# A change to a kernel

A Trainium2 kernel in raw Bass. Each change is traced through the code before it is run; then its result is given, and at the end why.

## The inputs

From the reference program:

~~~python
kernel_name = 'mk_conv_preact_d2_conv_nhwc32_3b29c3'
_drawn_inputs = setup_inputs
def setup_inputs(seed: int = 0):
    np.random.seed(seed)
    _w = jnp.asarray
    def _rec_inputs():
        import jax
        import jax.numpy as jnp
        _gk = jax.random.key(seed)
        x = -7.109e-05 + 0.9999 * jax.random.normal(jax.random.fold_in(_gk, 1), (8, 512, 512, 32), jnp.float32)
        return x
    x = _rec_inputs()
    def _L0_conv_setup():
        import jax, jax.numpy as jnp
        import numpy as np
        B, H, Wd, C = (8, 512, 512, 32)
        MODES = 32
        key = jax.random.key(seed)
        k1, k2 = jax.random.split(key)
        x = jax.random.normal(k1, (B, H, Wd, C), dtype=jnp.float32)
        scale = (2.0 / (C + C)) ** 0.5
        W = jax.random.normal(k2, (MODES, MODES, C, C), dtype=jnp.float32) * scale
        return {'x': x, 'W': W}
    _L0_conv_all = _L0_conv_setup()
    _L0_conv_in = {k: v for k, v in _L0_conv_all.items() if k in ('W', )}
    del _L0_conv_all
    def _L1_conv_setup():
        import jax, jax.numpy as jnp
        import numpy as np
        from jax import lax
        K = 5
        PAD = K - 1
        PAD_L = PAD // 2
        PAD_R = PAD - PAD_L
        def _mvcnn_down(inputs, w, b):
            kernel = jnp.transpose(w[:, :, 0, :], (1, 0, 2))
            def conv_row(x):
                return lax.conv_general_dilated(x, kernel, window_strides=(1,), padding=[(PAD_L, PAD_R)], dimension_numbers=('NWC', 'WIO', 'NWC'))
            rows = jnp.transpose(inputs, (1, 0, 2, 3))
            def step(carry, row):
                x = row + carry
                r = jax.nn.relu(conv_row(x) + b)
                return (r, r)
            init = jnp.zeros_like(rows[0])
            _, out_rows = lax.scan(step, init, rows)
            return jnp.transpose(out_rows, (1, 0, 2, 3))
        key = jax.random.key(seed)
        k1, k2 = jax.random.split(key)
        B, H, W, C = (16, 256, 256, 32)
        inputs = jax.random.normal(k1, (B, H, W, C), dtype=jnp.float32)
        w = jax.random.normal(k2, (C, K, 1, C), dtype=jnp.float32) * 0.05
        b = jnp.zeros((C,), dtype=jnp.float32)
        return {'inputs': inputs, 'w': w, 'b': b}
    _L1_conv_all = _L1_conv_setup()
    _L1_conv_in = {k: v for k, v in _L1_conv_all.items() if k in ('w', 'b', )}
    del _L1_conv_all
    return {
        "x": x,
        "L0_conv_W": _L0_conv_in["W"],
        "L1_conv_w": _L1_conv_in["w"],
        "L1_conv_b": _L1_conv_in["b"],
    }
def setup_inputs(seed=0):
    import zlib
    import numpy as np
    out = dict(_drawn_inputs(seed))
    spreads = {'L1_conv_b': (0.0, 0.1)}
    factors = {}
    for name, (base, spread) in spreads.items():
        noise = np.random.default_rng([zlib.crc32(name.encode()), seed]).standard_normal(out[name].shape)
        drawn = base * np.exp(spread * noise) if base else spread * noise
        out[name] = jnp.asarray(drawn.astype(out[name].dtype))
    for name, factor in factors.items():
        out[name] = (out[name] * factor).astype(out[name].dtype)
    return out
~~~

## The kernel

This version passes the check below. Parts that the changes do not touch are left out, as marked.

~~~python
from contextlib import ExitStack
import concourse.bass as bass
import numpy as np
from concourse import mybir
F32 = mybir.dt.float32
F32R = mybir.dt.float32r
ALU = mybir.AluOpType
ACT = mybir.ActivationFunctionType
AX = mybir.AxisListType
P = 128
BANK = 512
M = 32
GN_EPS = 1e-5
def table_layout(H):
    sizes = [("dft_h", H // P * 64), ("dft_w", 2 * 4 * 64), ("idft_h", H), ("idft_w", 4 * P),
             ("ident", P), ("ones", P), ("dc", P), ("cross", P), ("power", P), ("power0", P),
             ("same_group16", 16), ("same_group32", 32)]
    at, cols = 0, {}
    for name, n in sizes:
        cols[name] = (at, n)
        at += n
    return cols, at
def tables(H, W):
    cols, total = table_layout(H)
    out = np.zeros((P, total))
    def put(name, rows, values):
        at, n = cols[name]
        out[rows, at:at + n] = values.reshape(values.shape[0], n)
# ... lines 29 to 37 left out
    N = H * W
# ... lines 39 to 51 left out
    put("cross", rows, np.tile(2 * twice / N, 2)[:, None] * wide)
    put("power", rows, np.tile(np.where(k == 0, 0.5, 2.0) / N, 2)[:, None] * wide)
# ... lines 54 to 60 left out
def conv_preact_pair(nc, x, spec_w, conv_w, conv_b, tab, out):
    B, H, W, C = x.shape
    assert (B, W, C) == (8, 512, 32) and H % P == 0
    HH = H // P
    G = 2
    BG = B // G
    ROW = W * C
    TW = 32
    TILES = W // 2 // TW
    TILE = 2 * TW * C
    SQ_ACT = 10
    SQ_DVE = 16 - SQ_ACT
    CH = 4
    CHUNKS = H // CH
    V_DVE = C // 4
    V_ACT = C - V_DVE
    V_PART = B * CH * C // 4
    STEPS = 16
    N2 = float(2 * H * W)
    x_tiles = x.rearrange("b (hh p) (half i w) c -> b i hh p half (w c)", p=P, half=2, i=TILES)
    x_rows = x.rearrange("b h (j q) c -> b j h (q c)", q=4)
    out_rows = out.rearrange("b h (j q) c -> b j h (q c)", q=4)
    X_dram = nc.dram_tensor("modes_in", (B, 64, C, M), F32, kind="Internal").ap()
    O_dram = nc.dram_tensor("modes_out", (2 * B, M, M, C), F32, kind="Internal").ap()
    V_dram = nc.dram_tensor("row_spectra", (CHUNKS, 64, B, CH * C), F32, kind="Internal").ap()
    ctx = ExitStack()
    with ctx:
        def sb(name, cols):
            return ctx.enter_context(nc.sbuf_tensor(name, [P, cols], F32))
        def sem(name):
            return ctx.enter_context(nc.semaphore(name))
        cols, total = table_layout(H)
        T = sb("tables", total)
        def table(name, lo=0, hi=P):
            at, n = cols[name]
            return T[lo:hi, at:at + n]
        KB = 256
        arena = sb("arena", 164 * KB)
        def region(kb, size_kb):
            return arena[:, kb * KB:(kb + size_kb) * KB]
        tile = [region(32 * s, 8 * HH).rearrange("p (hh n) -> p hh n", hh=HH) for s in range(2)]
        Z = region(64, 32).rearrange("p (c w) -> p c w", c=C)
        ZT = region(96, 16).rearrange("p (c k) -> p c k", c=C)
        X = region(128, 32).rearrange("p (b n) -> p b n", b=B)
        sq = sb("sq", B * TILES * 16)
        SQ = TILE * HH // 16
# ... lines 107 to 110 left out
        XC = region(112, 16).rearrange("p (r n) -> p r n", r=2 * B)
        O = region(96, 32).rearrange("p (b n) -> p b n", b=B)
        LV = [region(64 + 16 * s, 16).rearrange("p (m d) -> p m d", d=C) for s in range(2)]
        VH = H // 2
        VS = [region(32 * s, H // 16).rearrange("p (h d) -> p h d", d=C) for s in range(2)]
# ... lines 116 to 119 left out
        Vc = [region(128 + 4 * s, 4) for s in range(2)]
# ... lines 121 to 123 left out
        V_parts = [ctx.enter_context(nc.sbuf_tensor(f"V_parts{s}", [P, G * BANK], F32R)) for s in range(2)]
        W_parts = [ctx.enter_context(nc.sbuf_tensor(f"W_parts{s}", [P, 4 * P], F32R)) for s in range(2)]
        conv = sb("conv_w", 4 * 64).rearrange("p (m n) -> p m n", m=4)
        bias, neg_bias = sb("bias", 1), sb("neg_bias", 1)
        small = sb("small", 16 * B).rearrange("p (n b) -> p n b", b=B)
# ... lines 129 to 131 left out
        ps = [ctx.enter_context(nc.psum_tensor(f"ps{i}", [P, BANK], F32)) for i in range(8)]
# ... lines 133 to 137 left out
        rowdft_done, z_copied = sem("rowdft_done"), sem("z_copied")
        zt_done, zt_copied = sem("zt_done"), sem("zt_copied")
        coldft_done, x_copied, x_stored = sem("coldft_done"), sem("x_copied"), sem("x_stored")
        xc_in, xc_scaled = sem("xc_in"), sem("xc_scaled")
        dve_step, sums_ready, sums_done = sem("dve_step"), sem("sums_ready"), sem("sums_done")
        var_ready, root_done = sem("var_ready"), sem("root_done")
        mix_done, o_copied, o_stored = sem("mix_done"), sem("o_copied"), sem("o_stored")
        o_in, lv_zero, lv_signed = sem("o_in"), sem("lv_zero"), sem("lv_signed")
        lv_in = [sem(f"lv_in{s}") for s in range(2)]
        v_done, v_copied_act, v_copied_dve = sem("v_done"), sem("v_copied_act"), sem("v_copied_dve")
        v_stored = [sem(f"v_stored{s}") for s in range(2)]
        norm1_ready = sem("norm1_ready")
        xin_in = [sem(f"xin_in{s}") for s in range(2)]
        vc_in = [sem(f"vc_in{s}") for s in range(2)]
        w_high, w_low, v_high, v_low = sem("w_high"), sem("w_low"), sem("v_high"), sem("v_low")
        y_done, x1_done, t_done, gx_done = sem("y_done"), sem("x1_done"), sem("t_done"), sem("gx_done")
        u_done, conv_done, r_done, rt_done = sem("u_done"), sem("conv_done"), sem("r_done"), sem("rt_done")
        out_done = sem("out_done")
        stored = [sem(f"stored{s}") for s in range(4)]
        def wait(eng, s, value):
            if not isinstance(value, int) or value > 0:
                eng.wait_ge(s, value)
        XT_USE = 16 * HH
        block = ctx.enter_context(nc.Block())
        @block.sync
        def _(sp):
            sp.dma_start(T[:, :], tab).then_inc(tables_in, 16)
            def load_tiles(b, first):
                for i in range(TILES):
                    if not (first and i < 2):
                        sp.wait_ge(squared, 2 * TILES * b + 2 * (i - 1))
                        sp.wait_ge(z_copied, 2 * TILES * b + 2 * (i - 1))
                    for hh in range(HH):
                        dst = tile[i % 2][:, hh, :].rearrange("p (half n) -> p half n", half=2)
                        src = x_tiles[b, i, hh] if first else x_tiles[bass.ds(b, 1), i, hh, :, :, :][0]
                        sp.dma_start(dst, src).then_inc(tile_in[i % 2], 16)
            load_tiles(0, True)
            with sp.Fori(1, B) as b:
                load_tiles(b, False)
            sp.wait_ge(squared, 2 * (B * TILES - 1))
            sp.wait_ge(z_copied, 2 * (B * TILES - 1))
            for k in range(8):
                for q in range(4):
                    src = spec_w[:, 8 * q + k].rearrange("kx c d -> c kx d")
                    sp.dma_start(spec[32 * q:32 * q + 32, k * 1024:(k + 1) * 1024]
                                 .rearrange("c (kx d) -> c kx d", d=C), src).then_inc(spec_in[k], 16)
            for part in range(2):
                sp.wait_ge(o_copied, 8 * (part + 1))
                for q in range(4):
                    at = 8 * q + 4 * part
                    sp.dma_start(O_dram[:, at:at + 4].rearrange("r k m d -> r (k m d)"),
                                 O_part[32 * q:32 * q + 16, 4096 * part:4096 * (part + 1)]).then_inc(o_stored, 16)
            sp.wait_ge(o_stored, 128)
            sp.wait_ge(lv_zero, 1)
            def load_pair(i):
                for s in range(2):
                    b = 2 * i + s
                    src = O_dram[2 * b:2 * b + 2].rearrange("ri ky kx d -> ri kx ky d")
                    for part in range(2):
                        for ri in range(2):
                            rows = 64 * s + 32 * part
                            m = 64 * s + 32 * (ri ^ part)
                            sp.dma_start(LV[i % 2][rows:rows + 32, m:m + 32, :], src[ri]).then_inc(lv_in[i % 2], 16)
            load_pair(0)
            for ri in range(2):
                sp.dma_start(O[32 * ri:32 * ri + 32],
                             O_dram.rearrange("(b ri) ky kx d -> ri ky b (kx d)", ri=2)[ri]).then_inc(o_in, 16)
            load_pair(1)
            for n in range(8):
                i, half = n // 2, n % 2
                sp.wait_ge(v_copied_act, V_ACT * (n + 1))
                sp.wait_ge(v_copied_dve, V_DVE * (n + 1))
                for s in range(2):
                    dst = V_dram[VH // CH * half:VH // CH * (half + 1), :, 2 * i + s].rearrange("n k m -> k n m")
                    sp.dma_start(dst, VS[n % 2][64 * s:64 * s + 64].rearrange("k (n h) d -> k n (h d)", h=CH)
                                 ).then_inc(v_stored[n % 2], 16)
                if half and i < 2:
                    load_pair(i + 2)
            def load_spectra(c, slot):
                wait(sp, v_low, 4 * (c - 1))
                sp.wait_ge(sums_ready, 2)
                for part in range(2):
                    src = V_dram[bass.ds(c, 1)][0].rearrange("k b m -> k (b m)")
                    sp.dma_start(Vc[slot % 2][64 * part:64 * part + 64, :], src).then_inc(vc_in[slot % 2], 16)
            def load_rows(c, slot):
                wait(sp, x1_done, 8 * c - 8)
                sp.wait_ge(v_copied_act, V_ACT * 8)
                for b in range(B):
                    sp.dma_start(x_in[slot % 2][:, b], x_rows[b, :, bass.ds(CH * c, CH), :]
                                 ).then_inc(xin_in[slot % 2], 16)
            def store_chunk(c, c_slot):
                sp.wait_ge(out_done, 8 * c + 8)
                sp.wait_ge(norm1_ready, 1)
                for b in range(B):
                    sp.dma_start(out_rows[b, :, bass.ds(CH * c, CH), :], x1[c_slot][:, b]
                                 ).then_inc(stored[c_slot], 16)
            load_rows(0, 0)
            for s in range(2):
                sp.wait_ge(v_stored[s], 4 * 32)
            load_spectra(0, 0)
            load_spectra(1, 1)
            load_rows(1, 1)
            for c in range(2, 4):
                load_spectra(c, c)
                load_rows(c, c)
# ... lines 243 to 258 left out
        def _(pool):
            nc.gpsimd.memset(conv[:, :, :], 0.0).then_inc(conv_zero, 1)
            pool.wait_ge(conv_zero, 1)
            n = 0
            for m, (shift, first) in enumerate(((-4, 0), (0, 0), (0, 2), (4, 2))):
                for i in range(4):
                    for o in range(first, first + 2):
                        tap = i + shift - o + 2
                        if 0 <= tap < 5:
                            pool.dma_start(conv[32 * i:32 * i + 32, m, 32 * (o % 2):32 * (o % 2) + 32],
                                           conv_w[:, tap, 0, :]).then_inc(conv_in, 16)
                            n += 1
            assert n == 20
            for i in range(4):
                pool.dma_start(bias[32 * i:32 * i + 32, :], conv_b.rearrange("(c n) -> c n", n=1)).then_inc(bias_in, 16)
            def turn_modes(b):
                pool.wait_ge(x_copied, 2 * b + 2)
                pool.dma_start(X_dram[bass.ds(b, 1)].rearrange("b k c m -> k b (c m)"),
                               X[0:64, bass.ds(b, 1), :]).then_inc(x_stored, 16)
                pool.wait_ge(x_stored, 16 * b + 16)
                for q in range(4):
                    for ri in range(2):
                        src = X_dram[bass.ds(b, 1), 32 * ri + 8 * q:32 * ri + 8 * q + 8][0]
                        dst = XC[32 * q:32 * q + 32, bass.ds(2 * b + ri, 1), :].rearrange("c r (k m) -> c (r k) m", k=8)
                        pool.dma_start(dst, src.rearrange("k c m -> c k m")).then_inc(xc_in, 16)
            with pool.Fori(0, B) as b:
                turn_modes(b)
            pool.wait_ge(coldft_done, 4 * B)
            for s in range(2):
                nc.gpsimd.memset(LV[s][0:64, 64:128, :], 0.0)
                last = nc.gpsimd.memset(LV[s][64:128, 0:64, :], 0.0)
            last.then_inc(lv_zero, 1)
        @block.tensor
        def _(pe):
            pe.wait_ge(tables_in, 16)
            dft_h = table("dft_h").rearrange("p (hh k) -> p hh k", hh=HH)
            dft_w = table("dft_w").rearrange("p (s w k) -> p s w k", s=2, w=4)
            ident = table("ident")
            def row_dft(b, i):
                pe.wait_ge(tile_in[i % 2], XT_USE * (TILES // 2 * b + i // 2 + 1))
                for blk in range(2):
                    n = 2 * TILES * b + 2 * i + blk
                    wait(pe, z_copied, n - 3)
                    for hh in range(HH):
                        for half in range(2):
                            at = half * TW * C + blk * BANK
                            last = nc.tensor.matmul(ps[(2 * i + blk) % 4][64 * half:64 * half + 64, :],
                                                    dft_h[:, hh, :], tile[i % 2][:, hh, at:at + BANK],
                                                    start=(hh == 0), stop=(hh == HH - 1))
                    last.then_inc(rowdft_done, 1)
            def transpose_z(b, sub, m):
                if m == 0:
                    pe.wait_ge(z_copied, 16 * b + 8 * sub + 8)
                wait(pe, zt_copied, 16 * b + 8 * sub + m - 1)
                for c in range(4):
                    last = nc.tensor.transpose(ps[4 + m % 2][:, P * c:P * (c + 1)],
                                               Z[:, 4 * m + c, P * sub:P * (sub + 1)], ident)
                last.then_inc(zt_done, 1)
            def column_dft(b, sub, e):
                pe.wait_ge(zt_copied, 16 * b + 8 * sub + 4 * e + 4)
                if sub == 0:
                    wait(pe, x_copied, 2 * b + e - 1)
                for k in range(4):
                    half, cs = k // 2, k % 2
                    at = 64 * half + 32 * cs
                    last = nc.tensor.matmul(ps[6 + e][0:64, :], dft_w[:, cs, 2 * half + sub, :],
                                            ZT[:, 16 * e:16 * e + 16, at:at + 32],
                                            start=(sub == 0 and k == 0), stop=(sub == 1 and k == 3))
                last.then_inc(coldft_done, 1)
            def behind(b, i, first):
                if first and i < 4:
                    return
                if i == 0:
                    column_dft(b - 1, 0, 1)
                if i == 4 and not first:
                    column_dft(b - 1, 1, 1)
                prev, sub = (b - 1, 1) if i < 4 else (b, 0)
                for m in (2 * (i % 4), 2 * (i % 4) + 1):
                    transpose_z(prev, sub, m)
                if i % 4 == 2:
                    column_dft(prev, sub, 0)
            def forward(b, first):
                for i in range(TILES):
                    row_dft(b, i)
                    behind(b, i, first)
# ... lines 344 to 365 left out
                                                start=True, stop=True)
                last.then_inc(mix_done, 1)
            idft_h = table("idft_h")
            n = 0
            for i in range(4):
                pe.wait_ge(lv_signed, i + 1)
                for half in range(2):
                    for d in range(C):
                        if n % 4 == 3:
                            wait(pe, v_copied_dve, n // 4)
                        else:
                            wait(pe, v_copied_act, 3 * (n // 4 - 1) + n % 4 + 1)
                        nc.tensor.matmul(ps[n % 4][:, 0:VH], LV[i % 2][:, :, d],
                                         idft_h[:, VH * half:VH * (half + 1)],
                                         start=True, stop=True).then_inc(v_done, 1)
                        n += 1
            pe.wait_ge(sums_ready, 2)
            nc.tensor.matmul(ps[4][:, 0:C * B], table("cross", 0, 64), R1[0:64, :], start=True, stop=False)
            nc.tensor.matmul(ps[4][:, 0:C * B], table("power", 0, 64), R2[0:64, :], start=False, stop=False)
            nc.tensor.matmul(ps[4][:, 0:C * B], table("power0", 0, 64), R3[0:64, :], start=False, stop=True)
            nc.tensor.matmul(ps[5][:, 0:C * B], table("dc", 0, 64),
                             O[0:64, :, 0:C], start=True, stop=True).then_inc(sums_done, 1)
            def column_idft(n, c, slot, q, g):
                if q == 0 and g == 0:
                    pe.wait_ge(v_low, 4 * (c + 1))
                wait(pe, x1_done, 2 * (n - 1) + g + 1)
                for part in range(2):
                    last = nc.tensor.matmul(ps[g][:, :], W_parts[part][:, P * q:P * (q + 1)],
                                            V_parts[slot % 2][:, BANK * g:BANK * (g + 1)],
                                            start=(part == 0), stop=(part == 1))
                last.then_inc(y_done, 1)
            def transpose_x1(n, slot, q, k):
                wait(pe, gx_done, 2 * (n - 1) + k + 1)
                for h in range(CH):
                    last = nc.tensor.transpose(ps[2 + k][:, P * h:P * (h + 1)], x1[slot][:, 2 * q + k, h, :], ident)
                last.then_inc(t_done, 1)
            def convolve(t, g):
                pe.wait_ge(u_done, 2 * t + g + 1)
                wait(pe, r_done, 2 * (t - 1) + g + 1)
                bank = ps[4 + g]
                for m, shift in ((0, 0), (2, 1), (1, 1), (3, 2)):
                    half = m // 2
                    last = nc.tensor.matmul(bank[64 * half:64 * half + 64, :], conv[:, m, :],
                                            u[g][:, :, shift:shift + P], start=(m % 2 == 0) if half == 0 else (m == 2),
                                            stop=(m % 2 == 1))
                last.then_inc(conv_done, 1)
            def transpose_r(t, t_slot, g):
                pe.wait_ge(r_done, 2 * t + g + 1)
                wait(pe, out_done, 2 * (t - 1) + g + 1)
                for b in range(BG):
                    last = nc.tensor.transpose(ps[6 + g][:, P * b:P * (b + 1)],
                                               r[g][t_slot % 2][:, P * b:P * (b + 1)], ident)
                last.then_inc(rt_done, 1)
            def prep_t(n, s):
                slot, q = s // 4, s % 4
                if q == 0:
                    pe.wait_ge(x1_done, 2 * n + 8)
                for k in range(2):
                    transpose_x1(n, slot % 4, q, k)
            pe.wait_ge(w_low, 1)
            for n in range(9):
                for g in range(G):
                    column_idft(n, n // 4, n // 4, n % 4, g)
            for n in range(5):
                prep_t(n, n)
            def steps(it):
                known = isinstance(it, int)
                for s in range(STEPS):
                    t = STEPS * it + s
                    slot, q = (s + 9) // 4, (s + 9) % 4
                    for g in range(G):
                        convolve(t, g)
                        if g == 1:
                            transpose_r(t, s, 0)
                        elif not (known and t == 0):
                            transpose_r(t - 1, s - 1, 1)
                        if not (known and t + 9 >= H):
                            column_idft(t + 9, 4 * it + slot, slot, q, g)
                    if not (known and t + 5 >= H):
                        prep_t(t + 5, s + 5)
# ... lines 446 to 452 left out
        def _(act):
# ... lines 454 to 476 left out
            def evac(s, e):
                act.wait_ge(mix_done, e + s + 1)
                for q in range(4):
                    dst = O_part[32 * q:32 * q + 16, bass.ds(BANK * (e + s), BANK)]
                    last = nc.scalar.activation(dst, ps[4 * s + q][32 * q:32 * q + 16, :], ACT.Copy)
                last.then_inc(o_copied, 1)
            with act.Fori(0, 8) as it:
                for s in range(2):
                    evac(s, 2 * it)
            for n in range(8):
                if n >= 2:
                    act.wait_ge(v_stored[n % 2], 32 * (n // 2))
                for d in range(C):
                    if d % 4 == 3:
                        continue
                    act.wait_ge(v_done, C * n + d + 1)
                    nc.scalar.activation(VS[n % 2][:, :, d], ps[d % 4][:, 0:VH], ACT.Copy).then_inc(v_copied_act, 1)
            act.wait_ge(var_ready, 2)
            nc.scalar.activation(small[:, 9, :], small[:, 8, :], ACT.Sqrt).then_inc(root_done, 1)
            def relu(t, t_slot, g):
                if isinstance(t, int) and t == H - 1:
                    act.wait_ge(conv_done, 2 * t + g + 1)
                else:
                    act.wait_ge(u_done, 2 * t + g + 3)
                wait(act, rt_done, 2 * (t - 2) + g + 1)
                nc.scalar.activation(r[g][t_slot % 2], ps[4 + g][:, :], ACT.Relu, bias=bias[:, 0:1]).then_inc(r_done, 1)
            def normalise(n, s):
                slot, q = s // 4, s % 4
                if q == 0:
                    wait(act, u_done, 2 * n - 8)
                for k in range(2):
                    b = 2 * q + k
                    act.wait_ge(t_done, 2 * n + k + 1)
                    nc.scalar.activation(gx[slot % 2][:, b], ps[2 + k][:, :].rearrange("p (h j) -> p h j", h=CH),
                                         ACT.Identity, scale=small[:, 11, b:b + 1],
                                         bias=small[:, 13, b:b + 1]).then_inc(gx_done, 1)
            def spectra_high(c, slot, k):
                if k == 0:
                    wait(act, y_done, 8 * c - 8)
                    act.wait_ge(vc_in[slot % 2], 32 * (slot // 2 + 1) + 16 * (c - slot))
                part = slice(V_PART * k, V_PART * (k + 1))
                nc.scalar.activation(V_parts[slot % 2][:, part], Vc[slot % 2][:, part], ACT.Copy).then_inc(v_high, 1)
            act.wait_ge(norm1_ready, 1)
            act.wait_ge(bias_in, 64)
            for c in range(3):
                for k in range(4):
                    spectra_high(c, c, k)
            spectra_high(3, 3, 0)
            for n in range(5):
                normalise(n, n)
            def steps(it):
                known = isinstance(it, int)
                for s in range(STEPS):
                    t = STEPS * it + s
                    relu(t, s, 0)
                    relu(t, s, 1)
                    if not (known and t + 5 >= H):
                        normalise(t + 5, s + 5)
                    slot, k = (s + 13) // 4, (s + 13) % 4
                    if not (known and 4 * it + slot >= CHUNKS):
                        spectra_high(4 * it + slot, slot, k)
# ... lines 538 to 542 left out
        def _(dve):
            chain = [0]
            def link(ins):
                chain[0] += 1
                ins.then_inc(dve_step, 1)
                dve.wait_ge(dve_step, chain[0])
# ... lines 549 to 552 left out
            def copy_zt(b, sub, m):
                dve.wait_ge(zt_done, 16 * b + 8 * sub + m + 1)
                wait(dve, coldft_done, 4 * b + 2 * sub + m // 4 - 1)
                nc.vector.tensor_copy(ZT[:, 4 * m:4 * m + 4, :],
                                      ps[4 + m % 2][:, :].rearrange("p (c k) -> p c k", c=4)).then_inc(zt_copied, 1)
            def copy_modes(b, e):
                dve.wait_ge(coldft_done, 4 * b + e + 3)
                dst = X[0:64, bass.ds(b, 1), BANK * e:BANK * (e + 1)].rearrange("p b n -> p (b n)")
                nc.vector.tensor_copy(dst, ps[6 + e][0:64, :]).then_inc(x_copied, 1)
            def behind(b, i, first):
                if first and i < 4:
                    return
                prev, sub = (b - 1, 1) if i < 4 else (b, 0)
                for m in (2 * (i % 4), 2 * (i % 4) + 1):
                    copy_zt(prev, sub, m)
                if not first and i in (3, 5):
                    copy_modes(b - 1, (i - 3) // 2)
# ... lines 570 to 602 left out
            def group_sum(dst, bank, n, mask):
                v = masked[:, 0:B * n].rearrange("p (b g) -> p b g", b=B)
                m = table(mask).rearrange("p (b g) -> p b g", b=1).broadcast_to([P, B, n])
                link(nc.vector.tensor_tensor(v, bank[:, 0:B * n].rearrange("p (b g) -> p b g", b=B), m, ALU.mult))
                link(nc.vector.tensor_reduce(dst, v, AX.X, ALU.add))
            def variance(total, total_sq, mean, var, tmp):
                link(nc.vector.tensor_scalar(mean, total, 1.0 / N2, None, ALU.mult))
                link(nc.vector.tensor_tensor(tmp, mean, mean, ALU.mult))
                link(nc.vector.scalar_tensor_tensor(var, total_sq, 1.0 / N2, tmp, ALU.mult, ALU.subtract))
                nc.vector.tensor_scalar(var, var, 0.0, GN_EPS, ALU.max, ALU.add).then_inc(var_ready, 1)
            def reciprocal_root(var, root, tmp, dst):
                link(nc.vector.reciprocal(tmp, root))
                link(nc.vector.tensor_tensor(tmp, tmp, var, ALU.mult))
                link(nc.vector.tensor_tensor(tmp, tmp, root, ALU.add))
                link(nc.vector.tensor_scalar(tmp, tmp, 0.5, None, ALU.mult))
                link(nc.vector.reciprocal(dst, tmp))
            group_sum(small[:, 0, :], ps[0], 16, "same_group16")
            group_sum(small[:, 1, :], ps[1], 32, "same_group32")
            variance(small[:, 1, :], small[:, 0, :], small[:, 5, :], small[:, 2, :], small[:, 4, :])
            dve.wait_ge(root_done, 1)
            reciprocal_root(small[:, 2, :], small[:, 3, :], small[:, 4, :], small[:, 6, :])
            dve.wait_ge(xc_in, 16 * 8 * B)
            zero_mode = XC[0:32, :, 0].rearrange("p (b ri) -> p b ri", ri=2)[:, :, 0]
            link(nc.vector.scalar_tensor_tensor(zero_mode, small[0:32, 1, :], -0.5, zero_mode, ALU.mult, ALU.add))
            for b in range(B):
                ins = nc.vector.tensor_scalar(XC[:, 2 * b:2 * b + 2, :], XC[:, 2 * b:2 * b + 2, :],
                                              small[:, 6, b:b + 1], None, ALU.mult)
            ins.then_inc(xc_scaled, 1)
            def sign_pair(i):
                dve.wait_ge(lv_in[i % 2], 128 * (i // 2 + 1))
                for s in range(2):
                    v = LV[i % 2][64 * s + 32:64 * s + 64, 64 * s:64 * s + 32, :]
                    ins = nc.vector.tensor_scalar(v, v, -1.0, None, ALU.mult)
                ins.then_inc(lv_signed, 1)
            def image_sums(b, step):
                pr = prod[0:64, 0:C * M].rearrange("p (c m) -> p c m", m=M)
                o_t = O[0:64, b].rearrange("p (m c) -> p c m", c=C)
                cs = slice(C * b, C * (b + 1))
                if step == 0:
                    return nc.vector.tensor_tensor(pr, X[0:64, b].rearrange("p (c m) -> p c m", m=M), o_t, ALU.mult)
                if step == 1:
                    return nc.vector.tensor_reduce(R1[0:64, cs], pr, AX.X, ALU.add)
                if step == 2:
                    return nc.vector.tensor_tensor(pr, o_t, o_t, ALU.mult)
                nc.vector.tensor_copy(R3[0:64, cs], pr[:, :, 0])
                return nc.vector.tensor_reduce(R2[0:64, cs], pr, AX.X, ALU.add)
            sign_pair(0)
            sign_pair(1)
            dve.wait_ge(o_in, 32)
            for m in range(8):
                if m in (3, 5):
                    sign_pair(m // 2 + 1)
                if m >= 2:
                    dve.wait_ge(v_stored[m % 2], 32 * (m // 2))
                for d in range(3, C, 4):
                    dve.wait_ge(v_done, C * m + d + 1)
                    nc.vector.tensor_copy(VS[m % 2][:, :, d], ps[3][:, 0:VH]).then_inc(v_copied_dve, 1)
                    if d % 8 == 7:
                        ins = image_sums(m, d // 8)
                        if m < 7 or d < C - 1:
                            link(ins)
            ins.then_inc(sums_ready, 1)
            dve.wait_ge(sums_done, 2)
            group_sum(small[:, 7, :], ps[4], 32, "same_group32")
            link(nc.vector.tensor_tensor(small[:, 7, :], small[:, 7, :], small[:, 0, :], ALU.add))
            group_sum(small[:, 10, :], ps[5], 32, "same_group32")
            link(nc.vector.tensor_tensor(small[:, 10, :], small[:, 10, :], small[:, 1, :], ALU.add))
            variance(small[:, 10, :], small[:, 7, :], small[:, 12, :], small[:, 8, :], small[:, 4, :])
            dve.wait_ge(root_done, 2)
            reciprocal_root(small[:, 8, :], small[:, 9, :], small[:, 4, :], small[:, 11, :])
            link(nc.vector.tensor_tensor(small[:, 13, :], small[:, 12, :], small[:, 11, :], ALU.mult))
            link(nc.vector.tensor_scalar(small[:, 13, :], small[:, 13, :], -1.0, bias[:, 0:1], ALU.mult, ALU.add))
            for g in range(G):
                nc.vector.memset(u[g][:, :, 0:1], 0.0)
                ins = nc.vector.memset(u[g][:, :, 129:130], 0.0)
            ins.then_inc(norm1_ready, 1)
            def spectra_low(c, slot, k):
                dve.wait_ge(v_high, 4 * c + k + 1)
                part = slice(V_PART * k, V_PART * (k + 1))
                low = V_parts[slot % 2][64:128, part]
                nc.vector.tensor_tensor(low, Vc[slot % 2][64:128, part], low.bitcast(F32), ALU.subtract).then_inc(v_low, 1)
            def add_y(n, s, it, g):
                slot, q = s // 4, s % 4
                if q == 0 and g == 0:
                    dve.wait_ge(xin_in[slot % 2], 128 * (slot // 2 + 1) + 256 * it)
                    wait(dve, stored[slot % 4], 128 * (slot // 4) + 128 * it)
                dve.wait_ge(y_done, 2 * n + g + 1)
                src = x_in[slot % 2][:, BG * g:BG * (g + 1), :, C * q:C * (q + 1)]
                dst = x1[slot % 4][:, BG * g:BG * (g + 1), :, C * q:C * (q + 1)]
                y = ps[g][:, :].rearrange("p (b h c) -> p b h c", b=BG, h=CH)
                nc.vector.tensor_tensor(dst, y, src, ALU.add).then_inc(x1_done, 1)
            def next_u(t, s, g):
                slot, row = (s + 1) // 4, (s + 1) % 4
                dve.wait_ge(conv_done, 2 * t + g + 1)
                if row == 0:
                    dve.wait_ge(gx_done, 2 * (t + 1) + 4 * g + 4)
                nc.vector.scalar_tensor_tensor(
                    u[g][:, :, 1:129], ps[4 + g][:, :].rearrange("p (b j) -> p b j", b=BG), neg_bias[:, 0:1],
                    gx[slot % 2][:, BG * g:BG * (g + 1), row, :], ALU.max, ALU.add).then_inc(u_done, 1)
            def add_r(t, s, g):
                dve.wait_ge(rt_done, 2 * t + g + 1)
                v = x1[s // 4 % 4][:, BG * g:BG * (g + 1), s % 4, :]
                nc.vector.tensor_tensor(v, ps[6 + g][:, :].rearrange("p (b n) -> p b n", b=BG), v,
                                        ALU.add).then_inc(out_done, 1)
            for n in range(9):
                if n % 4 == 0:
                    for k in range(4):
                        spectra_low(n // 4, n // 4, k)
                for g in range(G):
                    add_y(n, n, 0, g)
            spectra_low(3, 3, 0)
# ... lines 714 to 717 left out
            def steps(it):
                known = isinstance(it, int)
                for s in range(STEPS):
                    t = STEPS * it + s
                    for g in range(G):
                        if not (known and t + 1 >= H):
                            next_u(t, s, g)
                        if g == 1:
                            add_r(t, s, 0)
                        elif not (known and t == 0):
                            add_r(t - 1, s + STEPS - 1, 1)
                        if not (known and t + 9 >= H):
                            add_y(t + 9, s + 9, it, g)
                    slot, k = (s + 13) // 4, (s + 13) % 4
                    if not (known and 4 * it + slot >= CHUNKS):
                        spectra_low(4 * it + slot, slot, k)
# ... lines 734 to 738 left out
_INS = ["x", "L0_conv_W", "L1_conv_w", "L1_conv_b"]
def kernel(**inputs):
# ... lines 741 to 748 left out
    for name, a in named + [("tables", tables(shape[1], shape[2]))]:
        arrays[f"in_{name}_dram"] = a
        args.append(nc.dram_tensor(f"in_{name}_dram", a.shape, _mybir.dt.from_np(a.dtype), kind="ExternalInput").ap())
    args.append(nc.dram_tensor("out_0_dram", shape, _mybir.dt.float32, kind="ExternalOutput").ap())
# ... lines 753 to 756 left out
~~~

## The check

Each version is built for the chip and then run in the instruction-level simulator with its race detector on. The run must end, and the outputs must be finite and agree with the reference within bounds. A version can fail by a data race, a semaphore race, a deadlock, NaN or inf, wrong values, a read of memory that it has not written, or a refusal by the build. The simulator fills memory that was never written with NaN and refuses most reads of bytes that still belong to an earlier tile.

## Change 1, to the kernel above

~~~diff
--- before.py
+++ after.py
@@ -76,6 +76,7 @@
     V_ACT = C - V_DVE
     V_PART = B * CH * C // 4
     STEPS = 16
+    SPECTRA = [(0, 0), (0, 1), (1, 0), (1, 1), (2, 0), (3, 0), (2, 1), (3, 1)]
     N2 = float(2 * H * W)
     x_tiles = x.rearrange("b (hh p) (half i w) c -> b i hh p half (w c)", p=P, half=2, i=TILES)
     x_rows = x.rearrange("b h (j q) c -> b j h (q c)", q=4)
@@ -138,6 +139,7 @@
         rowdft_done, z_copied = sem("rowdft_done"), sem("z_copied")
         zt_done, zt_copied = sem("zt_done"), sem("zt_copied")
         coldft_done, x_copied, x_stored = sem("coldft_done"), sem("x_copied"), sem("x_stored")
+        last_x_stored, last_xc_in = sem("last_x_stored"), sem("last_xc_in")
         xc_in, xc_scaled = sem("xc_in"), sem("xc_scaled")
         dve_step, sums_ready, sums_done = sem("dve_step"), sem("sums_ready"), sem("sums_done")
         var_ready, root_done = sem("var_ready"), sem("root_done")
@@ -158,6 +160,16 @@
             if not isinstance(value, int) or value > 0:
                 eng.wait_ge(s, value)
         XT_USE = 16 * HH
+        def turn_modes(eng, b, written, count, read):
+            eng.wait_ge(x_copied, 2 * b + 2)
+            eng.dma_start(X_dram[bass.ds(b, 1)].rearrange("b k c m -> k b (c m)"),
+                          X[0:64, bass.ds(b, 1), :]).then_inc(written, 16)
+            eng.wait_ge(written, 16 * count)
+            for q in range(4):
+                for ri in range(2):
+                    src = X_dram[bass.ds(b, 1), 32 * ri + 8 * q:32 * ri + 8 * q + 8][0]
+                    dst = XC[32 * q:32 * q + 32, bass.ds(2 * b + ri, 1), :].rearrange("c r (k m) -> c (r k) m", k=8)
+                    eng.dma_start(dst, src.rearrange("k c m -> c k m")).then_inc(read, 16)
         block = ctx.enter_context(nc.Block())
         @block.sync
         def _(sp):
@@ -181,6 +193,7 @@
                     src = spec_w[:, 8 * q + k].rearrange("kx c d -> c kx d")
                     sp.dma_start(spec[32 * q:32 * q + 32, k * 1024:(k + 1) * 1024]
                                  .rearrange("c (kx d) -> c kx d", d=C), src).then_inc(spec_in[k], 16)
+            turn_modes(sp, B - 1, last_x_stored, 1, last_xc_in)
             for part in range(2):
                 sp.wait_ge(o_copied, 8 * (part + 1))
                 for q in range(4):
@@ -203,16 +216,18 @@
                 sp.dma_start(O[32 * ri:32 * ri + 32],
                              O_dram.rearrange("(b ri) ky kx d -> ri ky b (kx d)", ri=2)[ri]).then_inc(o_in, 16)
             load_pair(1)
-            for n in range(8):
-                i, half = n // 2, n % 2
+            def store_row_spectra(n):
+                i, half = SPECTRA[n]
                 sp.wait_ge(v_copied_act, V_ACT * (n + 1))
                 sp.wait_ge(v_copied_dve, V_DVE * (n + 1))
                 for s in range(2):
                     dst = V_dram[VH // CH * half:VH // CH * (half + 1), :, 2 * i + s].rearrange("n k m -> k n m")
                     sp.dma_start(dst, VS[n % 2][64 * s:64 * s + 64].rearrange("k (n h) d -> k n (h d)", h=CH)
                                  ).then_inc(v_stored[n % 2], 16)
-                if half and i < 2:
-                    load_pair(i + 2)
+            for n in range(6):
+                store_row_spectra(n)
+                if n in (1, 3):
+                    load_pair(n // 2 + 2)
             def load_spectra(c, slot):
                 wait(sp, v_low, 4 * (c - 1))
                 sp.wait_ge(sums_ready, 2)
@@ -221,7 +236,6 @@
                     sp.dma_start(Vc[slot % 2][64 * part:64 * part + 64, :], src).then_inc(vc_in[slot % 2], 16)
             def load_rows(c, slot):
                 wait(sp, x1_done, 8 * c - 8)
-                sp.wait_ge(v_copied_act, V_ACT * 8)
                 for b in range(B):
                     sp.dma_start(x_in[slot % 2][:, b], x_rows[b, :, bass.ds(CH * c, CH), :]
                                  ).then_inc(xin_in[slot % 2], 16)
@@ -231,12 +245,16 @@
                 for b in range(B):
                     sp.dma_start(out_rows[b, :, bass.ds(CH * c, CH), :], x1[c_slot][:, b]
                                  ).then_inc(stored[c_slot], 16)
+            for s in range(2):
+                sp.wait_ge(v_stored[s], 3 * 32)
+            load_spectra(0, 0)
+            load_spectra(1, 1)
+            store_row_spectra(6)
             load_rows(0, 0)
+            store_row_spectra(7)
+            load_rows(1, 1)
             for s in range(2):
                 sp.wait_ge(v_stored[s], 4 * 32)
-            load_spectra(0, 0)
-            load_spectra(1, 1)
-            load_rows(1, 1)
             for c in range(2, 4):
                 load_spectra(c, c)
                 load_rows(c, c)
@@ -271,18 +289,8 @@
             assert n == 20
             for i in range(4):
                 pool.dma_start(bias[32 * i:32 * i + 32, :], conv_b.rearrange("(c n) -> c n", n=1)).then_inc(bias_in, 16)
-            def turn_modes(b):
-                pool.wait_ge(x_copied, 2 * b + 2)
-                pool.dma_start(X_dram[bass.ds(b, 1)].rearrange("b k c m -> k b (c m)"),
-                               X[0:64, bass.ds(b, 1), :]).then_inc(x_stored, 16)
-                pool.wait_ge(x_stored, 16 * b + 16)
-                for q in range(4):
-                    for ri in range(2):
-                        src = X_dram[bass.ds(b, 1), 32 * ri + 8 * q:32 * ri + 8 * q + 8][0]
-                        dst = XC[32 * q:32 * q + 32, bass.ds(2 * b + ri, 1), :].rearrange("c r (k m) -> c (r k) m", k=8)
-                        pool.dma_start(dst, src.rearrange("k c m -> c k m")).then_inc(xc_in, 16)
-            with pool.Fori(0, B) as b:
-                turn_modes(b)
+            with pool.Fori(0, B - 1) as b:
+                turn_modes(pool, b, x_stored, b + 1, xc_in)
             pool.wait_ge(coldft_done, 4 * B)
             for s in range(2):
                 nc.gpsimd.memset(LV[s][0:64, 64:128, :], 0.0)
@@ -366,25 +374,28 @@
                                                 start=True, stop=True)
                 last.then_inc(mix_done, 1)
             idft_h = table("idft_h")
-            n = 0
-            for i in range(4):
+            def row_idft(step):
+                i, half = SPECTRA[step]
                 pe.wait_ge(lv_signed, i + 1)
-                for half in range(2):
-                    for d in range(C):
-                        if n % 4 == 3:
-                            wait(pe, v_copied_dve, n // 4)
-                        else:
-                            wait(pe, v_copied_act, 3 * (n // 4 - 1) + n % 4 + 1)
-                        nc.tensor.matmul(ps[n % 4][:, 0:VH], LV[i % 2][:, :, d],
-                                         idft_h[:, VH * half:VH * (half + 1)],
-                                         start=True, stop=True).then_inc(v_done, 1)
-                        n += 1
+                for d in range(C):
+                    n = C * step + d
+                    if n % 4 == 3:
+                        wait(pe, v_copied_dve, n // 4)
+                    else:
+                        wait(pe, v_copied_act, 3 * (n // 4 - 1) + n % 4 + 1)
+                    nc.tensor.matmul(ps[n % 4][:, 0:VH], LV[i % 2][:, :, d],
+                                     idft_h[:, VH * half:VH * (half + 1)],
+                                     start=True, stop=True).then_inc(v_done, 1)
+            for step in range(5):
+                row_idft(step)
             pe.wait_ge(sums_ready, 2)
             nc.tensor.matmul(ps[4][:, 0:C * B], table("cross", 0, 64), R1[0:64, :], start=True, stop=False)
             nc.tensor.matmul(ps[4][:, 0:C * B], table("power", 0, 64), R2[0:64, :], start=False, stop=False)
             nc.tensor.matmul(ps[4][:, 0:C * B], table("power0", 0, 64), R3[0:64, :], start=False, stop=True)
             nc.tensor.matmul(ps[5][:, 0:C * B], table("dc", 0, 64),
                              O[0:64, :, 0:C], start=True, stop=True).then_inc(sums_done, 1)
+            for step in range(5, 8):
+                row_idft(step)
             def column_idft(n, c, slot, q, g):
                 if q == 0 and g == 0:
                     pe.wait_ge(v_low, 4 * (c + 1))
@@ -426,8 +437,8 @@
             for n in range(9):
                 for g in range(G):
                     column_idft(n, n // 4, n // 4, n % 4, g)
-            for n in range(5):
-                prep_t(n, n)
+                if n >= 4:
+                    prep_t(n - 4, n - 4)
             def steps(it):
                 known = isinstance(it, int)
                 for s in range(STEPS):
@@ -483,16 +494,27 @@
             with act.Fori(0, 8) as it:
                 for s in range(2):
                     evac(s, 2 * it)
+            def spectra_high(c, slot, k):
+                if k == 0:
+                    wait(act, y_done, 8 * c - 8)
+                    act.wait_ge(vc_in[slot % 2], 32 * (slot // 2 + 1) + 16 * (c - slot))
+                part = slice(V_PART * k, V_PART * (k + 1))
+                nc.scalar.activation(V_parts[slot % 2][:, part], Vc[slot % 2][:, part], ACT.Copy).then_inc(v_high, 1)
             for n in range(8):
                 if n >= 2:
                     act.wait_ge(v_stored[n % 2], 32 * (n // 2))
+                if n == 7:
+                    for c in range(2):
+                        for k in range(4):
+                            spectra_high(c, c, k)
                 for d in range(C):
+                    if n == 6 and d == C // 2:
+                        act.wait_ge(var_ready, 2)
+                        nc.scalar.activation(small[:, 9, :], small[:, 8, :], ACT.Sqrt).then_inc(root_done, 1)
                     if d % 4 == 3:
                         continue
                     act.wait_ge(v_done, C * n + d + 1)
                     nc.scalar.activation(VS[n % 2][:, :, d], ps[d % 4][:, 0:VH], ACT.Copy).then_inc(v_copied_act, 1)
-            act.wait_ge(var_ready, 2)
-            nc.scalar.activation(small[:, 9, :], small[:, 8, :], ACT.Sqrt).then_inc(root_done, 1)
             def relu(t, t_slot, g):
                 if isinstance(t, int) and t == H - 1:
                     act.wait_ge(conv_done, 2 * t + g + 1)
@@ -510,19 +532,13 @@
                     nc.scalar.activation(gx[slot % 2][:, b], ps[2 + k][:, :].rearrange("p (h j) -> p h j", h=CH),
                                          ACT.Identity, scale=small[:, 11, b:b + 1],
                                          bias=small[:, 13, b:b + 1]).then_inc(gx_done, 1)
-            def spectra_high(c, slot, k):
-                if k == 0:
-                    wait(act, y_done, 8 * c - 8)
-                    act.wait_ge(vc_in[slot % 2], 32 * (slot // 2 + 1) + 16 * (c - slot))
-                part = slice(V_PART * k, V_PART * (k + 1))
-                nc.scalar.activation(V_parts[slot % 2][:, part], Vc[slot % 2][:, part], ACT.Copy).then_inc(v_high, 1)
             act.wait_ge(norm1_ready, 1)
             act.wait_ge(bias_in, 64)
-            for c in range(3):
-                for k in range(4):
-                    spectra_high(c, c, k)
-            spectra_high(3, 3, 0)
+            for k in range(4):
+                spectra_high(2, 2, k)
             for n in range(5):
+                if n == 3:
+                    spectra_high(3, 3, 0)
                 normalise(n, n)
             def steps(it):
                 known = isinstance(it, int)
@@ -621,7 +637,8 @@
             variance(small[:, 1, :], small[:, 0, :], small[:, 5, :], small[:, 2, :], small[:, 4, :])
             dve.wait_ge(root_done, 1)
             reciprocal_root(small[:, 2, :], small[:, 3, :], small[:, 4, :], small[:, 6, :])
-            dve.wait_ge(xc_in, 16 * 8 * B)
+            dve.wait_ge(xc_in, 16 * 8 * (B - 1))
+            dve.wait_ge(last_xc_in, 16 * 8)
             zero_mode = XC[0:32, :, 0].rearrange("p (b ri) -> p b ri", ri=2)[:, :, 0]
             link(nc.vector.scalar_tensor_tensor(zero_mode, small[0:32, 1, :], -0.5, zero_mode, ALU.mult, ALU.add))
             for b in range(B):
@@ -649,25 +666,32 @@
             sign_pair(0)
             sign_pair(1)
             dve.wait_ge(o_in, 32)
-            for m in range(8):
-                if m in (3, 5):
-                    sign_pair(m // 2 + 1)
+            def copy_row_spectra(m, sums):
                 if m >= 2:
                     dve.wait_ge(v_stored[m % 2], 32 * (m // 2))
                 for d in range(3, C, 4):
                     dve.wait_ge(v_done, C * m + d + 1)
                     nc.vector.tensor_copy(VS[m % 2][:, :, d], ps[3][:, 0:VH]).then_inc(v_copied_dve, 1)
-                    if d % 8 == 7:
-                        ins = image_sums(m, d // 8)
-                        if m < 7 or d < C - 1:
+                    if sums:
+                        ins = image_sums(2 * m + d // 16, d // 4 % 4)
+                        if m == 3 and d == C - 1:
+                            ins.then_inc(sums_ready, 1)
+                        else:
                             link(ins)
-            ins.then_inc(sums_ready, 1)
+            for m in range(4):
+                if m == 3:
+                    sign_pair(2)
+                copy_row_spectra(m, True)
+            copy_row_spectra(4, False)
+            sign_pair(3)
+            copy_row_spectra(5, False)
             dve.wait_ge(sums_done, 2)
             group_sum(small[:, 7, :], ps[4], 32, "same_group32")
             link(nc.vector.tensor_tensor(small[:, 7, :], small[:, 7, :], small[:, 0, :], ALU.add))
             group_sum(small[:, 10, :], ps[5], 32, "same_group32")
             link(nc.vector.tensor_tensor(small[:, 10, :], small[:, 10, :], small[:, 1, :], ALU.add))
             variance(small[:, 10, :], small[:, 7, :], small[:, 12, :], small[:, 8, :], small[:, 4, :])
+            copy_row_spectra(6, False)
             dve.wait_ge(root_done, 2)
             reciprocal_root(small[:, 8, :], small[:, 9, :], small[:, 4, :], small[:, 11, :])
             link(nc.vector.tensor_tensor(small[:, 13, :], small[:, 12, :], small[:, 11, :], ALU.mult))
@@ -681,6 +705,10 @@
                 part = slice(V_PART * k, V_PART * (k + 1))
                 low = V_parts[slot % 2][64:128, part]
                 nc.vector.tensor_tensor(low, Vc[slot % 2][64:128, part], low.bitcast(F32), ALU.subtract).then_inc(v_low, 1)
+            for c in range(2):
+                for k in range(4):
+                    spectra_low(c, c, k)
+            copy_row_spectra(7, False)
             def add_y(n, s, it, g):
                 slot, q = s // 4, s % 4
                 if q == 0 and g == 0:
@@ -705,9 +733,12 @@
                 nc.vector.tensor_tensor(v, ps[6 + g][:, :].rearrange("p (b n) -> p b n", b=BG), v,
                                         ALU.add).then_inc(out_done, 1)
             for n in range(9):
-                if n % 4 == 0:
+                if n == 0:
+                    dve.wait_ge(v_stored[0], 4 * 32)
+                if n == 8:
+                    dve.wait_ge(v_stored[1], 4 * 32)
                     for k in range(4):
-                        spectra_low(n // 4, n // 4, k)
+                        spectra_low(2, 2, k)
                 for g in range(G):
                     add_y(n, n, 0, g)
             spectra_low(3, 3, 0)
~~~

### Trace

1. Hunks in diff order.
- `SPECTRA`: a new order of (pair, half) for the eight row-inverse steps.
- Semaphores `last_x_stored` and `last_xc_in`. `turn_modes` takes an engine, and image 7 moves from pool to sync.
- sync: `store_row_spectra(n)` by table, six stores, then spectra loads 0 and 1, store 6, `load_rows(0, 0)`, store 7, `load_rows(1, 1)`. `load_rows` loses `sp.wait_ge(v_copied_act, V_ACT * 8)`.
- pool: the loop runs to B - 1.
- PE: `row_idft` 0 to 4, the sums matmuls (ps[4], ps[5]), `row_idft` 5 to 7. `prep_t` is interleaved from n = 4.
- ACT: the second Sqrt moves into step 6. `spectra_high` for chunks 0 and 1 moves ahead of step 7's copies, and chunk 3's first part moves later.
- DVE: waits on both xc semaphores, all image sums in steps 0 to 3, step 6 after `variance`, `spectra_low` 0 and 1 before step 7, and `v_stored` waits in the `add_y` prologue.

2. Image 7 on sync. `turn_modes(sp, B - 1, last_x_stored, 1, last_xc_in)` waits `x_copied` 16, stores, waits 16 on its own semaphore, then makes eight loads: 8*16 = 128. DVE waits `xc_in` 16*8*7 = 896 and `last_xc_in` 128. Pool's last count is 16*7 = 112 on `x_stored`, matching `b + 1`. Two issuers, two semaphores, disjoint XC rows 14 and 15: this closes. XC (112 to 128 KB) misses ZT (96 to 112 KB).

3. LV slots. Do `load_pair(2)` and `load_pair(3)` overwrite a pair in use? They are issued after stores 1 and 3, which wait for copies of steps 0 to 1 and 0 to 3, so pairs 0 and 1 have been consumed. `sign_pair(2)` before m = 3 waits `lv_in[0]` 256; `sign_pair(3)` after m = 4 waits `lv_in[1]` 256. PE step 4 needs `lv_signed` 3 and step 5 needs 4. Pair 2 stays in LV[0] for steps 4 and 6, pair 3 in LV[1] for steps 5 and 7. Closed.

4. Image sums. For m = 0, d = 3, 7, 11, 15 gives steps 0, 1, 2, 3 of image 0; d = 19 to 31 gives image 1. m = 3, d = 31 gives image 7 step 3 and increments `sums_ready`. All earlier ones go through `link`. PE's wait for 2 comes after step 4, whose matmuls need only copies that DVE can make, so no cycle. Vc slots lie on X images 0 and 1; `load_spectra` waits `sums_ready` 2, after the last read of X.

5. Are chunks 0 and 1 complete in DRAM? Each half has 256/4 = 64 chunks, so both are in half 0. Half 0 is stored at steps 0, 2, 4, 5. Sync waits 96 on each `v_stored` when exactly three steps per parity have been issued, so each is full. Steps 6 and 7 write half 1 only. The counts close this.

6. Deadlock around the Sqrt. ACT at n = 6, d = 16 waits `var_ready` 2; DVE raises it before `copy_row_spectra(6)`. DVE waits `root_done` 2 after step 6, and ACT has then issued it. At n = 7 ACT waits `vc_in[0]` 32 and `vc_in[1]` 32, which sync issued before store 6. DVE's `spectra_low` needs `v_high` 1 to 8, raised before step 7's copies, so copy 7 follows. No cycle appears.

7. `x_in` and x1 addresses are in left-out lines. The printed order has `load_rows(0, 0)` behind 7 steps of copies and `load_rows(1, 1)` behind 8, with `add_y` waiting for `v_stored[0]` 128 and, at n = 8, `v_stored[1]` 128. Nothing printed contradicts it.

8. Moving `spectra_high` and `spectra_low` ahead of step 7 changes what `v_low` implies. Which waits stood on it? In `column_idft` the first call has `pe.wait_ge(v_low, 4 * (c + 1))`, that is 4, then `wait(pe, x1_done, 2 * (n - 1) + g + 1)`, which is -1 for n = 0, g = 0 and 0 for g = 1: both skipped. It then writes `ps[g][:, :]`, banks ps[0] and ps[1].

Those are also row-inverse banks: `ps[n % 4][:, 0:VH]`. ACT reads ps[0], ps[1] and ps[2]; DVE reads ps[3]. Before the change, ACT made every `v_copied_act` copy before any `spectra_high`, so `v_low` 4 followed all ACT copies through `v_high`. Now `v_low` reaches 8 before either engine copies step 7.

9. Does another PE wait cover it? Step 7's last group has n = 252 to 255. n = 252 waits `v_copied_act` 3*62 + 1 = 187, the copy of d = 24. n = 253 waits 188, n = 254 waits 189, n = 255 waits `v_copied_dve` 63, the copy of d = 27. No PE wait asks for 190 (d = 28 from ps[0]) or 191 (d = 29 from ps[1]).

Next come `pe.wait_ge(w_low, 1)` and `column_idft(0, 0, 0, 0, 0)`. The increment of `w_low` is in left-out lines, but the printed stretch of DVE from the first `group_sum` through `add_y` has none, nor does ACT's from `evac` through the prologue; the weights' split therefore sits ahead of these copies. Lines after the prologue cannot supply it, since `add_y` there needs `y_done`, which comes after that wait.

10. First collision by hand. PE passes n = 254 when ACT has finished d = 26. ACT's next instruction is the d = 28 copy, reading ps[0] columns 0 to 255 on 128 partitions. PE issues n = 255 once DVE's d = 27 copy is done, then the first column matmul into all 512 columns of ps[0]. The ACT copy either is in flight or has not begun. The same holds for d = 29 on ps[1]. The Trainium skill's PSUM page states that two engines on one bank and quadrant at once raise an error and that the hardware does not arbitrate, so a semaphore must order them. Here none does.

11. Correction to any hope from `y_done` or DVE: `add_y` follows copy 7 on DVE, but that orders only DVE's reads of ps[3] and only after PE has written. `prep_t(0, 0)` waits `x1_done` 8, and the chunk 0 rows come from `load_rows(0, 0)`, issued before store 7; so ACT's d = 30 read of ps[2] is not ordered by a semaphore either.

12. Remaining places. `spectra_high(2, 2, 0)` waits `y_done` 8 and `vc_in[0]` 64, supplied by PE n = 0 to 3 and by `load_spectra(2, 2)`. `spectra_high(3, 3, 0)` at n = 3 of `normalise` waits `y_done` 16, met by column steps 4 to 7; PE's interleaved `prep_t(0, 0)` at n = 4 asks `gx_done` -1 and 0, skipped, and the later ones ask for `normalise` results ahead of n = 3, so this is live.

13. Weighing. Table order, counts and blocking order hold. The fault is a lost order: PE's first column matmuls overwrite ps[0] and ps[1] with ACT's last row-spectra copies unordered. It exists on every schedule and the timing makes overlap likely. Wrong values could follow, but the race detector meets the unordered pair first. The forecast is a data race.

Verdict before the run: it fails with a data race (chance of passing: 4 in 100).

### Result

The version failed with a data race.

~~~text
PsumBankConflict: PSUM bank conflict (core 0): PE WRITE(ps0) and the earlier Activation READ(ps0) both use PSUM bank 0, partitions 0-31, and nothing orders them: the earlier instruction is Activation instruction #905 and engine PE is only synchronized with Activation instructions through #904.
Prior Instruction I-7031 : ACT Activation wait:S[v_done]>=253 out=[dt.float32@arena_set+8220:[[41984, 128], [32, 256]]] in=[dt.float32@ps0_set:[[512, 128], [1, 256]], 0, 1, 0] func=ActivationFunctionType.Copy  update:S[v_copied_act]++1
Current Instruction I-3363 :  PE Matmult wait:S[v_low]>=4 out=[dt.float32@ps0_set:[[512, 128], [1, 512]]] in=[dt.float32r@V_parts0_set:[[1024, 128], [1, 512]], dt.float32r@W_parts0_set:[[512, 128], [1, 128]]] start_tensor_calc=True stop_tensor_calc=False tile_size=(128, 128) tile_position=(0, 0) 
~~~

## Trying a fix

Steps 8 to 10 found this: `v_done` 253 is step 7, d = 28, on ps[0], Activation #905, while PE's `v_low` 4 covers only #904. PE must wait for 192 `v_copied_act` before any column matmul, which also covers ps[1] and ps[2] (step 11).

~~~diff
--- before.py
+++ after.py
@@ -435,4 +435,5 @@
                     transpose_x1(n, slot % 4, q, k)
             pe.wait_ge(w_low, 1)
+            pe.wait_ge(v_copied_act, V_ACT * 8)
             for n in range(9):
                 for g in range(G):
~~~

`V_ACT * 8` is 24 * 8 = 192, every ACT row copy, so ps[0], ps[1] and ps[2] are free before PE reuses them. For ps[3], `x1_done` 8 follows DVE's last copy. No cycle arises: PE has issued all 256 row matmuls, and ACT's `spectra_high` before step 7 needs only loads that sync issues before store 6. The remaining risk is a second fault in left-out arena addresses, for `x_in`, `gx` or `u`, now written earlier. Chance of passing: 88 in 100.

The patched version passed the check.

The run confirms that the wait for 192 cures the race; the patched version was not run on a chip. The cause's "`v_low` 4 covers only #904" is false: `v_copied_act` 189, awaited at n = 254, covers #904. Nor must every column wait for 192: 190 frees `ps[0]`, 191 `ps[1]`. That overlap is given up. The arena risk concerned left-out lines; the run showed no fault there.

## Why change 1 failed

The deciding rule, from the message and the Trainium skill's PSUM page, is that two engines on one bank and quadrant need ordering. Before the change, ACT's program order put all 192 row-spectra copies ahead of every `spectra_high`, so `v_low` protected the banks. The page says the hardware does not arbitrate and colliding reads return wrong data, so on a chip this version could give wrong values; it was not run on one.

The trace in hindsight. Steps 8 to 10 decided it. Step 9's claim about `w_low` rested partly on left-out lines; the message confirms that nothing ordered the pair.

Step 4, "need only copies that DVE can make": step 4's matmuls also wait on ACT, the first for `v_copied_act` 94. No cycle follows.

Step 8, "before either engine copies step 7": DVE's step 7 copies follow `v_low` 8, but ACT waits for no `v_low` and may make its copies of d = 0 to 6 before it. From d = 8 on, ACT's copies follow it too, because PE's n = 231 waits for `v_copied_dve` 57, DVE's first step 7 copy. The missing order is the same.

Step 10, "either is in flight or has not begun": the copy may also have finished; it is only unordered.

Step 12, "the later ones ask for `normalise` results ahead of n = 3": `prep_t(4, 4)` asks `gx_done` 7 and 8, from `normalise(3, 3)`; it follows column step 7, so this stays live.

Step 11's second fault, d = 30 on `ps[2]`, is real by the code, though the message does not show it; the patched version's wait for 192 removes it.

To carry over. When work that raises a semaphore is moved ahead of other work on the same engine, list each wait that relied on the old program order. For PSUM banks reused by the next phase, check that the last copies out of each bank are still ordered before the next writes to it, by a wait for their own count or through a chain of waits and program order.
